# A change to a kernel

A Trainium2 kernel in Tile. Each change is traced through the code before it is run; then its result is given, and at the end why.

## The inputs

From the reference program:

~~~python
kernel_name = 'mk_decoder_postln_d1_seqx_r4_25ef60'
~~~

The reference program's inputs, by name, type and shape:

~~~text
x: float32 [32, 256, 256]
ctx_1024: float32 [32, 256, 256]
L0_attn_W_in: float32 [1024, 256]
L0_attn_b_in: float32 [1024]
L0_attn_conv_w: float32 [512, 1, 3]
L0_attn_conv_b: float32 [512]
L0_attn_W_x: float32 [96, 512]
L0_attn_W_dt: float32 [512, 64]
L0_attn_b_dt: float32 [512]
L0_attn_A_log: float32 [512, 16]
L0_attn_W_out: float32 [256, 512]
L0_attn_b_out: float32 [256]
L0_xattn_w_q: float32 [256, 256]
L0_xattn_b_q: float32 [256]
L0_xattn_w_k: float32 [256, 256]
L0_xattn_b_k: float32 [256]
L0_xattn_w_v: float32 [256, 256]
L0_xattn_b_v: float32 [256]
L0_xattn_w_o: float32 [256, 256]
L0_xattn_b_o: float32 [256]
L0_ffn_w1: float32 [8, 256, 704]
L0_ffn_w3: float32 [8, 256, 704]
L0_ffn_w2: float32 [8, 704, 256]
~~~

## The kernel

This version passes the check below. Parts that the changes do not touch are left out, as marked.

~~~python
from contextlib import ExitStack
import concourse.bass as bass
import concourse.tile as tile
from concourse import mybir
from concourse.masks import make_identity
from concourse._compat import with_exitstack
F32 = mybir.dt.float32
AF = mybir.ActivationFunctionType
ALU = mybir.AluOpType
AX = mybir.AxisListType
PSUM = bass.MemoryType.PSUM
DRAM = bass.MemoryType.DRAM
P = 128
B, L, D = 32, 256, 256
DI, NS, DTR = 512, 16, 64
NDC = DI // P
CHUNK = 64
NL = 8
DL = 16
NQ = NS // NL
GB = 2
STRIP = DL * GB
NBLK = DI // STRIP
NJ = P // STRIP
STEPS = B * NBLK
AHEAD = 3
HBUFS = 6
RING = 6
H, DK = 16, 16
NG = 4
XP = DTR + 1 + 2 * NS
E, FF = 8, 704
NFC = 6
CT = L // E
LANDING = 4.5
PATIENCE = 15.0
MARGIN = 0.5
EPS = 1e-5
class Clock:
    def __init__(self):
        self.at = {"PE": 0.0, "ACT": 0.0, "DVE": 0.0, "POOL": 0.0, "SP": 0.0}
        self.base = 0.0
        self.now = 0.0
    def spend(self, engine, us, after=0.0):
        self.at[engine] = max(self.at[engine], after, self.base) + us
        return self.at[engine] + 0.3
class Chain:
    def __init__(self, gen, lag):
        self.gen, self.lag, self.over = gen, lag, False
        self.ready, self.engine = 0.0, "SP"
    def time(self):
        t = self.ready() if callable(self.ready) else self.ready
        return t if t is None or self.engine != "DVE" else t + MARGIN
    def step(self, clock, base):
        clock.base = base
        try:
            self.ready, self.engine = next(self.gen)
        except StopIteration:
            self.over = True
def in_order(clock, chains):
    while True:
        live = [(c, c.time()) for c in chains if not c.over]
        if not live:
            return
        able = [(max(t, clock.at[c.engine]), t + c.lag, n, c) for n, (c, t) in enumerate(live)
                if t is not None]
        assert able, "no chain can go on"
        first = min(able)
        rivals = [x for x in able if x[3].engine == first[3].engine and x[0] <= first[0] + 0.15]
        start, _, _, c = min(rivals, key=lambda x: x[1:3])
        clock.now = max(clock.now, start)
        c.step(clock, start)
@with_exitstack
def decoder_kernel(ctx: ExitStack, tc: tile.TileContext, a: dict, out: bass.AP):
    nc = tc.nc
    clock = Clock()
    spend = clock.spend
    cpool = ctx.enter_context(tc.tile_pool(name="const", bufs=1))
    dram = ctx.enter_context(tc.tile_pool(name="dram", bufs=1, space=DRAM))
    ident = cpool.tile([P, P], F32, name="ident")
    make_identity(nc, ident)
    power = cpool.tile([P, 2, 1], F32, name="power")
    nc.gpsimd.memset(power, -0.5)
    x2d = dram.tile([B, L, D], F32, name="x2d")
    ph = ctx
    ph.enter_context(tc.manual_schedule())
    wp = ph.enter_context(tc.tile_pool(name="w", bufs=1))
    keep = ph.enter_context(tc.tile_pool(name="keep", bufs=1))
    unit1 = ph.enter_context(tc.tile_pool(name="unit1", bufs=1))
    unit2 = ph.enter_context(tc.tile_pool(name="unit2", bufs=2))
    unit3 = ph.enter_context(tc.tile_pool(name="unit3", bufs=3))
    esp = ph.enter_context(tc.tile_pool(name="esp", bufs=4))
    ldp = ph.enter_context(tc.tile_pool(name="ldp", bufs=AHEAD + 1))
    hp = ph.enter_context(tc.tile_pool(name="hp", bufs=HBUFS))
    small = ph.enter_context(tc.tile_pool(name="small", bufs=4))
    bcd = ph.enter_context(tc.tile_pool(name="bcd", bufs=2, space=DRAM))
    ps_bu = ph.enter_context(tc.tile_pool(name="ps_bu", bufs=1, space=PSUM))
    ps_mm = ph.enter_context(tc.tile_pool(name="ps_mm", bufs=RING, space=PSUM))
    xs, x1s, cts = {}, {}, {}
    def load_x(b):
        xs[b] = unit2.tile([P, 2, D], F32, tag="x", name=f"x_{b}")
        nc.sync.dma_start(xs[b], a["x"][b].rearrange("(t p) d -> p t d", p=P))
        xs_at[b] = clock.now + LANDING
    def load_x1(b):
        x1s[b] = unit2.tile([P, 2, D], F32, tag="x1", name=f"x1_{b}")
        nc.sync.dma_start(x1s[b], a["x"][b].rearrange("(t p) d -> p t d", p=P))
    def load_ctx(b):
        cts[b] = unit1.tile([P, 2, L], F32, tag="ctxT", name=f"ctxT_{b}")
        nc.sync.dma_start(cts[b], a["ctxT"][b].rearrange("(k p) t -> p k t", p=P))
    def weight(name, rows, cols):
        t = wp.tile([P, rows // P, cols], F32, name=name)
        nc.sync.dma_start(t, a[name].rearrange("(k p) c -> p k c", p=P))
        return t
    def column(name, cols):
        t = wp.tile([P, cols], F32, name=name)
        nc.sync.dma_start(t, a[name])
        return t
    def row(name):
        t = wp.tile([P, D], F32, name=name)
        nc.sync.dma_start(t, a[name].partition_broadcast(P))
        return t
    w_in = weight("w_in", D, 2 * DI)
    b_in = column("b_in", 2 * NDC)
    conv_w = column("conv_w", NDC * 3)
    conv_b = column("conv_b", NDC)
    w_x = wp.tile([P, NDC, XP], F32, name="w_x")
    nc.gpsimd.memset(w_x[:, :, DTR : DTR + 1], 0.0)
    src = a["w_x"].rearrange("(k p) c -> p k c", p=P)
    nc.sync.dma_start(w_x[:, :, :DTR], src[:, :, :DTR])
    nc.sync.dma_start(w_x[:, :, DTR + 1 :], src[:, :, DTR:])
    w_dt = wp.tile([DTR + 1, DI], F32, name="w_dt")
    nc.sync.dma_start(w_dt[:DTR], a["w_dt"])
    for c in range(NDC):
        src = a["b_dt"][:, c : c + 1].rearrange("p o -> o p")
        nc.sync.dma_start(w_dt[DTR:, c * P : (c + 1) * P], src)
    one = wp.tile([P, 1], F32, name="one")
    nc.gpsimd.memset(one, 0.0)
    nc.gpsimd.memset(one[DTR : DTR + 1], 1.0)
    a_neg = wp.tile([P, NJ, GB, NDC * NQ], F32, name="a_neg")
    src = a["a_log"].rearrange("(j r g) (k n) -> j g k r n", r=DL, g=GB, n=NL)
# ... lines 141 to 145 left out
    nc.scalar.activation(a_neg, a_neg, AF.Exp)
    nc.vector.tensor_scalar_mul(a_neg, a_neg, -1.0)
    b_out = row("b_out")
    w_k = weight("w_k", D, NG * P)
    b_k = column("b_k", NG)
    w_v = weight("w_v", D, D)
    w_out = weight("w_out", DI, D)
    w_q = weight("w_q", D, NG * P)
    b_q = column("b_q", NG)
    w_o = weight("w_o", D, D)
    b_o = row("b_o")
    b_v = wp.tile([P, 2, 1], F32, name="b_v")
    nc.sync.dma_start(b_v, a["b_v"].rearrange("(k p o) -> p k o", p=P, o=1))
    xpad = keep.tile([P, NDC, L + 2], F32, name="xpad")
    for i in range(2):
        nc.vector.tensor_scalar_mul(xpad[:, :, i], b_in[:, :NDC], -1.0)
    for k in range(3):
        t = small.tile([P, NDC], F32, tag="ln_st", name="tap_b")
# ... lines 164 to 166 left out
    taps = keep.tile([P, NDC * 3, P], F32, name="taps")
# ... lines 168 to 170 left out
    for i in range(3):
        t = keep.tile([P, GB, NQ, L], F32, name=f"da_{i}")
        nc.gpsimd.memset(t, 0.0)
        das.append(t)
    sel_y = keep.tile([P, GB, STRIP], F32, name="sel_y")
    nc.gpsimd.memset(sel_y, 0.0)
    for g in range(GB):
        at = sel_y[:, g].rearrange("p (r g) -> p g r", g=GB)[:, g]
        nc.gpsimd.memset(at, 1.0)
        for base, sign in ((0, 1), (NL - 1, -1)):
# ... lines 181 to 189 left out
    sel_b = keep.tile([XP - NS, NQ, P], F32, name="sel_b")
# ... lines 191 to 196 left out
        base=-DTR - 1,
# ... lines 198 to 200 left out
    v = keep.tile([P, 2, H, 32], F32, name="v")
    nc.gpsimd.memset(v, 0.0)
    nc.gpsimd.memset(v[:, :, :, DK : DK + 1], 1.0)
    mpad = keep.tile([P, 2, NG, P], F32, name="mpad")
    nc.gpsimd.memset(mpad, 0.0)
    asking = []
    free = [0.0] * RING
    def take(n, rank, t):
        asking.append(rank)
        def when():
            if len(free) < n or min(asking) < rank:
                return None
            return max(t, sorted(free)[n - 1])
        yield when, "PE"
        asking.remove(rank)
        free.sort()
        del free[:n]
    def done(n, t):
        free.extend(n * [t])
    def bank(name):
        return ps_mm.tile([P, 2 * L], F32, tag="mm", name=name)
    bv = unit1.tile([P, 2, P], F32, tag="xT", name="bv")
    nc.vector.tensor_copy(bv, b_v.to_broadcast([P, 2, P]))
    ps = bank("ps_bv")
    for k in range(2):
        nc.tensor.matmul(ps[:, :D], bv[:, k, :], w_o[:, k, :], start=(k == 0), stop=(k == 1))
    nc.vector.tensor_tensor(b_o, ps[:, :D], b_o, ALU.add)
    MM = 0.43
    EV = {1: 0.47, 2: 0.6, 4: 1.06}
    VE = {1: 0.41, 2: 0.69}
    GP = {1: 0.7, 2: 1.27, 4: 2.36}
    def layernorm(tiles, t):
        n = len(tiles)
        mv = small.tile([P, n, 2], F32, tag="ln_mv", name="ln_mv")
        for i, x in enumerate(tiles):
            st = small.tile([P, 6], F32, tag="ln_st", name="ln_st")
# ... lines 237 to 239 left out
        rstd = small.tile([P, n, 1], F32, tag="ln_rstd", name="ln_rstd")
        nc.gpsimd.tensor_scalar_add(rstd, mv[:, :, 1:2], EPS)
        nc.gpsimd.tensor_tensor(rstd, rstd, power[:, :n, :], ALU.pow)
        off = small.tile([P, n, 1], F32, tag="ln_off", name="ln_off")
# ... lines 244 to 250 left out
        return spend("ACT", 0.6 * n)
    def transposes(src):
        ps = bank("ps_tr").rearrange("p (k t n) -> p k t n", k=2, t=2)
        for k in range(2):
            for t in range(2):
                nc.tensor.transpose(ps[:, k, t, :], src[:, t, k * P : (k + 1) * P], ident)
        return ps.rearrange("p k t n -> p k (t n)"), spend("PE", 0.6)
    def product(name, lefts, rights):
        ps = bank(name).rearrange("p (j n) -> p j n", j=2)
        for j in range(2):
            terms = list(zip(lefts(j), rights(j)))
            for k, (l, r) in enumerate(terms):
                nc.tensor.matmul(ps[:, j, :], l, r, start=(k == 0), stop=(k == len(terms) - 1))
        return ps, spend("PE", 2 * len(terms) * MM)
    def biased(dst, f, bias, ps, c2, first=0):
        for c in (2 * c2, 2 * c2 + 1):
            nc.scalar.activation(
                dst[:, c], ps[:, c % 2], f, bias=bias[:, first + c : first + c + 1]
            )
        return spend("ACT", 2 * EV[1])
    xs_at, xps, dds, sress, bcds, ygs, spread, silus = {}, {}, {}, {}, {}, {}, {}, []
    gated, stored = {}, []
    def exps():
        nc.scalar.preload_act_table_set("natural_log_exp_and_others")
        spend("ACT", 1.28)
    def pre(b):
        yield from take(1, 3, xs_at[b])
        ps, t = transposes(xs.pop(b))
        yield t, "ACT"
        xT = unit1.tile([P, 2, L], F32, tag="xT", name=f"xT_{b}")
# ... lines 281 to 283 left out
        def project(m2):
            return product(
                "ps_in",
                lambda j: [w_in[:, k, (2 * m2 + j) * P : (2 * m2 + j + 1) * P] for k in range(2)],
                lambda j: [xT[:, k, :] for k in range(2)],
            )
# ... lines 290 to 298 left out
        for m2, (ps, t) in enumerate(pss):
# ... lines 300 to 305 left out
        sres = unit3.tile([P, NDC, L], F32, tag="sres", name=f"sres_{b}")
# ... lines 307 to 314 left out
        for c2 in range(2):
# ... lines 316 to 320 left out
            pss.append(ps)
            yield t - 0.3, "PE" if c2 == 0 else "ACT"
        spend("ACT", 1.28)
        u = unit1.tile([P, NDC, L], F32, tag="u", name=f"u_{b}")
        for c2 in range(2):
            t = biased(u, AF.Silu, conv_b, pss[c2], c2)
            done(1, t)
        nc.scalar.activation(sres, sres, AF.Silu)
        spend("ACT", EV[4])
        sress[b] = sres
# ... lines 331 to 333 left out
        yield from take(1, 3, t)
        ps = bank("ps_x")[:, :L]
        for k in range(NDC):
            nc.tensor.matmul(
# ... lines 338 to 340 left out
        xp = unit2.tile([P, L], F32, tag="xp", name=f"xp_{b}")
# ... lines 342 to 344 left out
        xps[b] = xp
        bcds[b] = bcd.tile([NS, L], F32, tag="bcd", name=f"bcd_{b}")
# ... lines 347 to 359 left out
        z = unit1.tile([P, NDC, L], F32, tag="delta", name=f"delta_{b}")
        e = unit1.tile([P, NDC, L], F32, tag="e", name=f"ez_{b}")
        for c2, (ps, t) in enumerate(pss):
# ... lines 363 to 367 left out
        nc.scalar.activation(e, e, AF.Exp, scale=-1.0)
        yield spend("ACT", EV[4]), "POOL"
        for h in range(2):
            cc = slice(2 * h, 2 * h + 2)
            lost = unit1.tile([P, 2, L], F32, tag="xT", name=f"lost_{b}")
            nc.gpsimd.tensor_scalar(lost, e[:, cc], 1.0, -1.0, op0=ALU.add, op1=ALU.add)
            nc.gpsimd.tensor_tensor(lost, e[:, cc], lost, ALU.subtract)
            nc.gpsimd.tensor_tensor(z[:, cc], z[:, cc], lost, ALU.add)
            yield spend("POOL", 3 * GP[2]), "POOL" if h == 0 else "ACT"
        nc.scalar.activation(e, e, AF.Ln, bias=1.0)
        yield spend("ACT", EV[4]), "POOL"
        nc.gpsimd.tensor_tensor(z, z, e, ALU.add)
# ... lines 380 to 382 left out
        dds[b] = bcd.tile([2, DI, L], F32, tag="dd", name=f"dd_{b}")
# ... lines 384 to 388 left out
        nc.sync.dma_start(dds[b][1].rearrange("(c p) t -> p c t", p=P), u)
        spread[b] = t + 3.0
    def pres():
        for b in range(B):
            yield from pre(b)
        while silus:
            silus.pop(0)()
    loads, lds_at, c_bcs, b_bcs, das_of, bus, hs = {}, {}, {}, {}, {}, {}, {}
    decayed, recurred, summable = {}, {}, {}
    h_free = [0.0] * HBUFS
    def load_step(i):
        b, k = divmod(i, NBLK)
        t = ldp.tile([P, 2, GB, L], F32, tag="ld", name=f"ld_{b}_{k}")
        for s in range(2):
            src = dds[b][s, k * STRIP : (k + 1) * STRIP].rearrange("(r g) t -> r (g t)", g=GB)
            nc.sync.dma_start(
                t[:, s].rearrange("p g t -> p (g t)"),
                src.unsqueeze(1).to_broadcast([DL, NL, GB * L]),
            )
        loads[i] = t
        lds_at[i] = clock.now + LANDING
    def load_c(b):
        t = unit2.tile([P, NQ, L], F32, tag="c_bc", name=f"c_bc_{b}")
        for q in range(NQ):
            src = bcds[b][q * NL : (q + 1) * NL]
            nc.sync.dma_start(t[:, q], src.unsqueeze(0).to_broadcast([DL, NL, L]))
        c_bcs[b] = t
    def spread_b(b):
        t = ps_bu.tile([P, NQ, L], F32, tag="b_bc", name=f"b_bc_{b}")
        xp = xps.pop(b)
        for q in range(NQ):
            nc.tensor.matmul(t[:, q, :], sel_b[:, q, :], xp[: XP - NS], start=True, stop=True)
        b_bcs[b] = t, spend("PE", NQ * MM)
# ... lines 422 to 440 left out
    def scan():
# ... lines 442 to 445 left out
        for i in range(STEPS):
# ... lines 447 to 450 left out
            yield max(lds_at[i], b_bcs[b][1], recurred.get(i - 1, 0.0) - 0.3 - MARGIN), "DVE"
            b_bc = b_bcs[b][0]
            for g in range(GB):
                if g:
                    yield t - 0.3 - MARGIN, "DVE"
                bu = ps_bu.tile([P, NQ, L], F32, tag="bu", name="bu")
                nc.vector.tensor_tensor(
                    bu, loads[i][:, 1, g].unsqueeze(1).to_broadcast([P, NQ, L]), b_bc, ALU.mult
                )
                t = spend("DVE", 0.66)
                if g == GB - 1:
                    del loads[i]
                    if k == NBLK - 1 and b + 1 < B:
                        yield t, "PE"
                        spread_b(b + 1)
                t -= 0.3 + MARGIN
                if g == 0:
                    yield lambda: (
                        max(t, decayed[i], min(h_free)) if i in decayed and h_free else None
                    ), "DVE"
                    h_free.sort()
                    del h_free[0]
                    h = hs[i] = hp.tile([P, GB, NQ, L], F32, tag="h", name="h")
                else:
                    yield t, "DVE"
                nc.vector.tensor_tensor_scan(
                    h[:, g].rearrange("p q t -> p (q t)"),
                    das_of[i][:, g].rearrange("p q t -> p (q t)"),
                    bu.rearrange("p q t -> p (q t)"),
                    0.0,
                    op0=ALU.mult,
                    op1=ALU.add,
                )
                t = spend("DVE", 1.17)
            del das_of[i]
            recurred[i] = t
    def weighted():
        for i in range(STEPS):
            yield lambda: recurred.get(i), "POOL"
            c_bc = c_bcs[i // NBLK].unsqueeze(1).to_broadcast([P, GB, NQ, L])
            nc.gpsimd.tensor_tensor(hs[i], hs[i], c_bc, ALU.mult)
            summable[i] = spend("POOL", GP[4])
    def sums():
        for i in range(NJ - 1, STEPS, NJ):
# ... lines 495 to 510 left out
            t = spend("PE", GB * NQ * MM + 0.3)
            h_free.extend(NJ * [t])
            for j in range(NJ):
                del hs[i - j]
            yield t, "DVE"
            if c == 0:
                ygs[b] = unit2.tile([P, NDC, L], F32, tag="yg", name=f"yg_{b}")
# ... lines 518 to 520 left out
            if c == NDC - 1:
                gated[b] = t
    kts, x1Ts, attended, oSs, ending = {}, {}, [], [], []
    def keys():
        for b in range(B):
            load_ctx(b)
            t0 = clock.now + LANDING
            yield lambda: max(t0, attended[-1] if b else 0.0) if len(attended) >= b else None, "PE"
            ctxT = cts.pop(b)
            kT = unit1.tile([P, NG, L], F32, tag="kT", name=f"kT_{b}")
            for g2 in range(2):
                yield from take(1, 4, t0)
                ps, t = product(
                    "ps_qk",
                    lambda j: [
                        w_k[:, k, (2 * g2 + j) * P : (2 * g2 + j + 1) * P] for k in range(2)
                    ],
                    lambda j: [ctxT[:, k, :] for k in range(2)],
                )
                yield t, "ACT"
                t = biased(kT, AF.Identity, b_k, ps, g2)
                done(1, t)
            yield from take(1, 4, t0)
            ps, t = product(
                "ps_v",
                lambda t: [ctxT[:, k, t * P : (t + 1) * P] for k in range(2)],
                lambda t: [w_v[:, k, :] for k in range(2)],
            )
            yield t, "ACT"
            nc.scalar.copy(v[:, :, :, :DK], ps.rearrange("p t (h d) -> p t h d", d=DK))
            t = spend("ACT", EV[2])
            done(1, t)
            kts[b] = kT, t
    def mixes():
        for b in range(B):
            if b >= 2:
                yield lambda: stored[b - 2] + 3.0 if len(stored) >= b - 1 else None, "SP"
            load_x1(b)
            yield clock.now + LANDING, "POOL"
            x1 = x1s[b]
            nc.gpsimd.tensor_tensor(
                x1, x1, b_out.unsqueeze(1).to_broadcast([P, 2, D]), ALU.add
            )
            spend("POOL", GP[2])
            yield lambda: gated.get(b), "PE"
            yield from take(1, 2, gated[b])
            yg = ygs.pop(b)
            ps, t = product(
                "ps_out",
                lambda t: [yg[:, k, t * P : (t + 1) * P] for k in range(NDC)],
                lambda t: [w_out[:, k, :] for k in range(NDC)],
            )
            yield t, "DVE"
            nc.vector.tensor_tensor(x1, ps, x1, ALU.add)
            t = spend("DVE", VE[2])
            done(1, t)
            t = yield from layernorm([x1[:, t, :] for t in range(2)], t)
            yield lambda: None if x1Ts else t, "PE"
            yield from take(1, 2, t)
            ps, t = transposes(x1)
            yield t, "ACT"
            x1T = unit1.tile([P, 2, L], F32, tag="x1T", name=f"x1T_{b}")
            nc.scalar.copy(x1T, ps)
            t = spend("ACT", EV[2])
            done(1, t)
            x1Ts[b] = x1T, t
            yield t, "POOL"
            nc.gpsimd.tensor_tensor(x1, x1, b_o.unsqueeze(1).to_broadcast([P, 2, D]), ALU.add)
            spend("POOL", GP[2])
    def attn(b):
        yield lambda: x1Ts[b][1] if b in x1Ts else None, "PE"
        x1, (x1T, tx) = x1s.pop(b), x1Ts[b]
        qT = unit1.tile([P, NG, L], F32, tag="qT", name=f"qT_{b}")
        for g2 in range(2):
            yield from take(1, 2, tx)
            ps, t = product(
                "ps_qk",
                lambda j: [w_q[:, k, (2 * g2 + j) * P : (2 * g2 + j + 1) * P] for k in range(2)],
                lambda j: [x1T[:, k, :] for k in range(2)],
            )
            yield t, "ACT"
            tq = biased(qT, AF.Identity, b_q, ps, g2)
            done(1, tq)
        del x1Ts[b]
        yield lambda: max(tq, kts[b][1]) if b in kts else None, "PE"
        kT = kts.pop(b)[0]
        def scores(g, left, right):
            ss = [bank("s").rearrange("p (t n) -> p t n", t=2) for _ in range(4)]
            for t in range(2):
                for j in range(4):
                    r = 32 * j
                    nc.tensor.matmul(
                        ss[j][:, t, :],
                        left[r : r + 32, g, t * P : (t + 1) * P],
                        right[r : r + 32, g, :],
                        start=True,
                        stop=True,
                    )
            return ss, spend("PE", 2 * MM + 0.5)
        t = tq
        for g in range(NG):
            yield from take(4, 2, tq)
            ss, ts = scores(g, qT, kT)
            for j, s in enumerate(ss):
                yield ts, "DVE"
                nc.vector.tensor_reduce(mpad[:, :, g, 32 * j + DK], s, AX.X, ALU.max)
                t = spend("DVE", VE[2])
                done(1, t)
        for g2 in range(2):
            yield from take(1, 2, t)
            ps = bank("ps_m").rearrange("p (j t n) -> p j t n", j=2, t=2)
            for j in range(2):
                for n in range(2):
                    nc.tensor.transpose(ps[:, j, n, :], mpad[:, n, 2 * g2 + j, :], ident)
            yield spend("PE", 0.6), "DVE"
            q2 = qT[:, 2 * g2 : 2 * g2 + 2, :]
            nc.vector.tensor_tensor(q2, q2, ps.rearrange("p j t n -> p j (t n)"), ALU.subtract)
            tq = spend("DVE", VE[2])
            done(1, tq)
        def attend(g, ess):
            oT = bank("ps_oT")[:, :L]
            for k in range(2):
                for j in range(4):
                    nc.tensor.matmul(
                        oT[32 * j : 32 * j + 32, :],
                        v[:, k, 4 * g + j, :],
                        ess[j][:, k, :],
                        start=(k == 0),
                        stop=(k == 1),
                        tile_position=(0, 32 * j),
                        skip_group_check=True,
                    )
            return oT, spend("PE", 2 * MM + 0.3)
        last, oS, te = None, None, 0.0
        for g in range(NG + 1):
            if g < NG:
                yield from take(4, 2, tq)
                ss, ts = scores(g, kT, qT)
            if g:
                yield from take(1, 0, te)
                oT, to = attend(g - 1, last)
            if g < NG:
                ess = []
                for s in ss:
                    yield ts, "ACT"
                    es = esp.tile([P, 2, L], F32, tag="es", name="es")
                    nc.scalar.activation(es, s, AF.Exp, scale=1.0 / DK**0.5)
                    ess.append(es)
                    te = spend("ACT", EV[2])
                    done(1, te)
                last = ess
            else:
                attended.append(to)
            if g:
                if g % 2:
                    yield lambda: None if oSs else to, "ACT"
                    oS = unit1.tile([P, 2, L], F32, tag="oT", name="oS")
# ... lines 678 to 685 left out
    def finishes():
        for b in range(B):
            yield from finish(b)
    def finish(b):
        att = unit1.tile([P, 2, H, DK], F32, tag="att", name=f"att_{b}")
        HH = H // 2
        for g2 in range(2):
# ... lines 693 to 702 left out
            rec = small.tile([P, 2, HH, 1], F32, tag="rec", name="rec")
# ... lines 704 to 714 left out
        ps, t = transposes(att.rearrange("p t h d -> p t (h d)"))
        yield t, "ACT"
        aT = unit1.tile([P, 2, L], F32, tag="aT", name=f"aT_{b}")
# ... lines 718 to 721 left out
        ps, t = product(
            "ps_o",
            lambda t: [aT[:, k, t * P : (t + 1) * P] for k in range(2)],
            lambda t: [w_o[:, k, :] for k in range(2)],
        )
# ... lines 727 to 734 left out
    def attns():
        for b in range(B):
            yield from attn(b)
    REST = FF - (NFC - 1) * P
    FOUR = P // CT
    LATE = 2
    UNITS = [
# ... lines 742 to 747 left out
    class Buffers:
        def __init__(self, own):
            self.own, self.units = own, []
            self.free = {"w13": [0.0, 0.0], "w2": [0.0] if own else 3 * [0.0]}
        def w13(self):
            if self.own:
                t = unit2.tile([P, 2, FF], F32, tag="w13", name="w13")
                return [t[:, k] for k in range(2)]
            return [ldp.tile([P, FF], F32, tag="ld", name="w13y") for _ in range(2)]
        def w2(self):
            if self.own:
                t = unit1.tile([P, NFC, D], F32, tag="w2", name="w2")
                return [t[:, :3], t[:, 3:]]
            return [hp.tile([P, 3, D], F32, tag="h", name="w2y") for _ in range(2)]
        def h(self, u, n):
            m = 2 * L // n
            if self.own:
                t = unit1.tile([P, 3 * m, n], F32, tag="h_ff", name=f"h_{u}")
                return [t[:, b * m : b * m + m, :] for b in range(3)]
            return [
                unit1.tile([P, m, n], F32, tag=tag, name=f"h_{tag}_{u}")
                for tag in ("u", "delta", "e")
            ]
        def x(self, u):
            pool, tag = (unit2, "xe") if self.own else (unit3, "sres")
            return pool.tile([P, 2, D], F32, tag=tag, name=f"xe_{u}")
        def xT(self, u):
            tag = "x2T" if self.own else "xT"
            return unit1.tile([P, 2, 2, P], F32, tag=tag, name=f"x2T_{u}")
    def fetches(bufs, kind):
        n = 0
        yield lambda: 0.0 if bufs.own or len(gated) == B else None, "SP"
        while todo or n < len(bufs.units):
            if n == len(bufs.units):
                bufs.units.append(todo.pop(0))
            u = bufs.units[n]
            n += 1
            for which in ("w1", "w3") if kind == "w13" else ("w2",):
                for e in sorted(set(UNITS[u][1])):
                    yield lambda: min(bufs.free[kind]) if bufs.free[kind] else None, "SP"
                    bufs.free[kind].remove(min(bufs.free[kind]))
                    if kind == "w13":
                        t = bufs.w13()
                        for k in range(2):
                            nc.sync.dma_start(t[k], a[which][e, k * P : (k + 1) * P])
                    else:
                        t = bufs.w2()
                        src = a["w2"][e, : 3 * P].rearrange("(k p) d -> p k d", p=P)
                        nc.sync.dma_start(t[0], src)
                        src = a["w2"][e, 3 * P : 5 * P].rearrange("(k p) d -> p k d", p=P)
                        nc.sync.dma_start(t[1][:, :2, :], src)
                        nc.sync.dma_start(t[1][:REST, 2, :], a["w2"][e, 5 * P :])
                    w_tiles[u, which, e] = t
                    w_at[u, which, e] = clock.now + 2 * LANDING
    def rows_of(t, u, j):
        (b, e) = UNITS[u][0][j], UNITS[u][1][j]
        return t[b : b + FOUR, CT * e : CT * (e + 1), :]
    def load_xe(bufs, u):
        xes[u] = bufs.x(u)
        for j in range(2):
            nc.sync.dma_start(xes[u][:, j, :], rows_of(x2d, u, j))
        x_at[u] = clock.now + LANDING
    def input_of(u):
        last = UNITS[u][0][1] + FOUR - 1
        return stored[last] + 3.0 if len(stored) > last else None
    def expert_unit(bufs, u, follower):
# ... lines 814 to 818 left out
        FS = [(e, f) for e in ee for f in range(NFC - 1)] + [(e, NFC - 1) for e in ee]
# ... lines 820 to 824 left out
        ps = bank("ps_xe").rearrange("p (k e n) -> p k e n", k=2, e=2)
# ... lines 826 to 831 left out
        tx = spend("ACT", EV[2])
# ... lines 833 to 848 left out
        def weights(which, b):
            need = [(u, which, FS[m_in * b + i][0]) for i in range(m_in)]
            return lambda: max(w_at[x] for x in need) if all(x in w_at for x in need) else None
        def parts(b):
            if m_in * b + m_in <= len(FS) - len(ee):
                return [(P, 0, m_in)]
            return [(P, 0, m_in - len(ee)), (REST, m_in - len(ee), m_in)]
# ... lines 856 to 871 left out
        def silu():
            for b in range(3):
                for m, i, j in parts(b):
                    nc.scalar.activation(h[b][:m, i:j, :], h[b][:m, i:j, :], AF.Silu)
            th.append(spend("ACT", 2.4))
# ... lines 877 to 931 left out
    def units(bufs):
        n = 0
        while todo or n < len(bufs.units):
            yield lambda: 0.0 if n < len(bufs.units) or not todo else None, "SP"
            if n < len(bufs.units):
                u = bufs.units[n]
                n += 1
                follower = lambda: bufs.units[n] if n < len(bufs.units) else None
                yield from expert_unit(bufs, u, follower)
    load_x(0)
    xs_at[0] = LANDING
    chains = [
# ... lines 944 to 949 left out
        Chain(finishes(), -3.0),
        Chain(pres(), 1.0),
        Chain(keys(), 1.5),
    ]
    for own in (True, False):
        bufs = Buffers(own)
        chains += [Chain(fetches(bufs, "w13"), 0.0), Chain(fetches(bufs, "w2"), 0.0)]
        chains += [Chain(units(bufs), 3.0)]
    in_order(clock, chains)
def _laid_out(i):
    import numpy as np
    def heads(w):
        p = np.zeros((H, 32) + w.shape[1:], w.dtype)
        p[:, :DK] = w.reshape((H, DK) + w.shape[1:])
        return p
    def columns(v):
        v = v.reshape(-1, P, int(np.prod(v.shape[1:], dtype=int)))
        return v.transpose(1, 0, 2).reshape(P, -1)
    b_k = heads(i["L0_xattn_b_k"])
    b_k[:, DK] = 1.0
    return {
        "x": i["x"],
        "ctxT": i["ctx_1024"].transpose(0, 2, 1),
        "w_in": i["L0_attn_W_in"].T,
        "b_in": columns(i["L0_attn_b_in"]),
        "conv_w": columns(i["L0_attn_conv_w"]),
        "conv_b": columns(i["L0_attn_conv_b"]),
        "w_x": i["L0_attn_W_x"].T,
        "w_dt": i["L0_attn_W_dt"].T,
        "b_dt": columns(i["L0_attn_b_dt"]),
        "a_log": columns(i["L0_attn_A_log"]),
        "w_out": i["L0_attn_W_out"].T,
        "b_out": i["L0_attn_b_out"],
        "w_q": heads(i["L0_xattn_w_q"]).reshape(NG * P, D).T,
        "b_q": columns(heads(i["L0_xattn_b_q"]).reshape(-1)),
        "w_k": heads(i["L0_xattn_w_k"]).reshape(NG * P, D).T,
        "b_k": columns(b_k.reshape(-1)),
        "w_v": i["L0_xattn_w_v"].T,
        "b_v": i["L0_xattn_b_v"],
        "w_o": i["L0_xattn_w_o"].T,
        "b_o": i["L0_xattn_b_o"],
        "w1": i["L0_ffn_w1"],
        "w3": i["L0_ffn_w3"],
        "w2": i["L0_ffn_w2"],
    }
def kernel(**inputs):
# ... lines 996 to 1000 left out
    for name, v in _laid_out({k: np.asarray(v) for k, v in inputs.items()}).items():
        v = np.ascontiguousarray(v)
        arrays[f"in_{name}"] = v
        aps[name] = nc.dram_tensor(
            f"in_{name}", v.shape, mybir.dt.from_np(v.dtype), kind="ExternalInput"
        ).ap()
    out = nc.dram_tensor("out", (B, L, D), F32, kind="ExternalOutput").ap()
# ... lines 1008 to 1012 left out
~~~

## The check

Each version is built for the chip and then run in the instruction-level simulator with its race detector on. The run must end, and the outputs must be finite and agree with the reference within bounds. A version can fail by a data race, a semaphore race, a deadlock, NaN or inf, wrong values, a read of memory that it has not written, or a refusal by the build. The simulator fills memory that was never written with NaN and refuses most reads of bytes that still belong to an earlier tile. Tile gives a tile its slot at its first write; tiles of one tag take their slots in the order in which the code first writes them, while other ready work may be reordered; a deadlock over slots is found when the kernel is built.

## Change 1, to the kernel above

~~~diff
--- before.py
+++ after.py
@@ -25,7 +25,7 @@
 STEPS = B * NBLK
 AHEAD = 3
 HBUFS = 6
-RING = 6
+RING = 5
 H, DK = 16, 16
 NG = 4
 XP = DTR + 1 + 2 * NS
@@ -42,8 +42,16 @@
         self.base = 0.0
         self.now = 0.0
     def spend(self, engine, us, after=0.0):
-        self.at[engine] = max(self.at[engine], after, self.base) + us
+        import sys
+        from collections import defaultdict
+        if not hasattr(self,"busy"): self.idle=defaultdict(float); self.busy=defaultdict(float)
+        st_=max(self.at[engine], after, self.base)
+        self.idle[engine,sys._getframe(1).f_lineno]+=st_-self.at[engine]
+        self.busy[engine]+=us
+        self.at[engine] = st_ + us
         return self.at[engine] + 0.3
+TR = []
+VERB = False
 class Chain:
     def __init__(self, gen, lag):
         self.gen, self.lag, self.over = gen, lag, False
@@ -64,11 +72,21 @@
             return
         able = [(max(t, clock.at[c.engine]), t + c.lag, n, c) for n, (c, t) in enumerate(live)
                 if t is not None]
+        if not able:
+            for c,t in live:
+                g=c.gen
+                while g.gi_yieldfrom is not None and hasattr(g.gi_yieldfrom,'gi_frame'): g=g.gi_yieldfrom
+                print(c.gen.gi_code.co_name,g.gi_frame.f_lineno,t)
         assert able, "no chain can go on"
         first = min(able)
         rivals = [x for x in able if x[3].engine == first[3].engine and x[0] <= first[0] + 0.15]
         start, _, _, c = min(rivals, key=lambda x: x[1:3])
         clock.now = max(clock.now, start)
+        nm_=c.gen.gi_code.co_name
+        if TR and 2540<start<2700 and nm_ in TR:
+            g=c.gen
+            while g.gi_yieldfrom is not None and hasattr(g.gi_yieldfrom,'gi_frame'): g=g.gi_yieldfrom
+            print('P',nm_,c.engine,'ready %.1f start %.1f'%(c.time(),start),'line',g.gi_frame.f_lineno)
         c.step(clock, start)
 @with_exitstack
 def decoder_kernel(ctx: ExitStack, tc: tile.TileContext, a: dict, out: bass.AP):
@@ -119,6 +137,19 @@
         t = wp.tile([P, D], F32, name=name)
         nc.sync.dma_start(t, a[name].partition_broadcast(P))
         return t
+    def heads(n):
+        w = wp.tile([P, 2, D], F32, name="w_" + n)
+        src = a["w_" + n].rearrange("(k p) (h c) -> p k h c", p=P, c=32)
+        for k in range(2):
+            dst = w[:, k].rearrange("p (h c) -> p h c", c=DK)
+            nc.sync.dma_start(dst, src[:, k, :, :DK])
+        bias = wp.tile([P, 2], F32, name="b_" + n)
+        for h in range(H):
+            r = DK * (h % 8)
+            j = 32 * (h % 4)
+            src = a["b_" + n][j : j + DK, h // 4 : h // 4 + 1]
+            nc.sync.dma_start(bias[r : r + DK, h // 8 : h // 8 + 1], src)
+        return w, bias
     w_in = weight("w_in", D, 2 * DI)
     b_in = column("b_in", 2 * NDC)
     conv_w = column("conv_w", NDC * 3)
@@ -146,12 +177,10 @@
     nc.scalar.activation(a_neg, a_neg, AF.Exp)
     nc.vector.tensor_scalar_mul(a_neg, a_neg, -1.0)
     b_out = row("b_out")
-    w_k = weight("w_k", D, NG * P)
-    b_k = column("b_k", NG)
+    w_k, b_k = heads("k")
     w_v = weight("w_v", D, D)
     w_out = weight("w_out", DI, D)
-    w_q = weight("w_q", D, NG * P)
-    b_q = column("b_q", NG)
+    w_q, b_q = heads("q")
     w_o = weight("w_o", D, D)
     b_o = row("b_o")
     b_v = wp.tile([P, 2, 1], F32, name="b_v")
@@ -201,8 +230,10 @@
     v = keep.tile([P, 2, H, 32], F32, name="v")
     nc.gpsimd.memset(v, 0.0)
     nc.gpsimd.memset(v[:, :, :, DK : DK + 1], 1.0)
-    mpad = keep.tile([P, 2, NG, P], F32, name="mpad")
-    nc.gpsimd.memset(mpad, 0.0)
+    kT = keep.tile([P, NG, L], F32, name="kT")
+    nc.gpsimd.memset(kT, 1.0)
+    qT = keep.tile([P, NG, L], F32, name="qT")
+    tops = keep.tile([P, 2, H], F32, name="tops")
     asking = []
     free = [0.0] * RING
     def take(n, rank, t):
@@ -215,6 +246,12 @@
         asking.remove(rank)
         free.sort()
         del free[:n]
+    def more(n):
+        if sum(t <= clock.now for t in free) < n or len(asking) > 1 and min(asking) < 2:
+            return 0
+        free.sort()
+        del free[:n]
+        return n
     def done(n, t):
         free.extend(n * [t])
     def bank(name):
@@ -225,7 +262,7 @@
     for k in range(2):
         nc.tensor.matmul(ps[:, :D], bv[:, k, :], w_o[:, k, :], start=(k == 0), stop=(k == 1))
     nc.vector.tensor_tensor(b_o, ps[:, :D], b_o, ALU.add)
-    MM = 0.43
+    MM = 0.47
     EV = {1: 0.47, 2: 0.6, 4: 1.06}
     VE = {1: 0.41, 2: 0.69}
     GP = {1: 0.7, 2: 1.27, 4: 2.36}
@@ -268,7 +305,7 @@
                 dst[:, c], ps[:, c % 2], f, bias=bias[:, first + c : first + c + 1]
             )
         return spend("ACT", 2 * EV[1])
-    xs_at, xps, dds, sress, bcds, ygs, spread, silus = {}, {}, {}, {}, {}, {}, {}, []
+    xs_at, xps, dds, sress, bcds, ygs, us, spread, silus = {}, {}, {}, {}, {}, {}, {}, {}, []
     gated, stored = {}, []
     def exps():
         nc.scalar.preload_act_table_set("natural_log_exp_and_others")
@@ -321,16 +358,20 @@
             pss.append(ps)
             yield t - 0.3, "PE" if c2 == 0 else "ACT"
         spend("ACT", 1.28)
-        u = unit1.tile([P, NDC, L], F32, tag="u", name=f"u_{b}")
+        u = unit2.tile([P, NDC, L], F32, tag="u", name=f"u_{b}")
         for c2 in range(2):
             t = biased(u, AF.Silu, conv_b, pss[c2], c2)
             done(1, t)
+        us[b] = u, t
         nc.scalar.activation(sres, sres, AF.Silu)
         spend("ACT", EV[4])
         sress[b] = sres
         while silus:
             silus.pop(0)()
         exps()
+    def sizes(b):
+        yield lambda: us[b][1] if b in us else None, "PE"
+        u, t = us[b]
         yield from take(1, 3, t)
         ps = bank("ps_x")[:, :L]
         for k in range(NDC):
@@ -367,13 +408,12 @@
             done(1, t)
         nc.scalar.activation(e, e, AF.Exp, scale=-1.0)
         yield spend("ACT", EV[4]), "POOL"
-        for h in range(2):
-            cc = slice(2 * h, 2 * h + 2)
-            lost = unit1.tile([P, 2, L], F32, tag="xT", name=f"lost_{b}")
-            nc.gpsimd.tensor_scalar(lost, e[:, cc], 1.0, -1.0, op0=ALU.add, op1=ALU.add)
-            nc.gpsimd.tensor_tensor(lost, e[:, cc], lost, ALU.subtract)
-            nc.gpsimd.tensor_tensor(z[:, cc], z[:, cc], lost, ALU.add)
-            yield spend("POOL", 3 * GP[2]), "POOL" if h == 0 else "ACT"
+        for c in range(NDC):
+            lost = unit1.tile([P, L], F32, tag="lost", name=f"lost_{b}")
+            nc.gpsimd.tensor_scalar(lost, e[:, c], 1.0, -1.0, op0=ALU.add, op1=ALU.add)
+            nc.gpsimd.tensor_tensor(lost, e[:, c], lost, ALU.subtract)
+            nc.gpsimd.tensor_tensor(z[:, c], z[:, c], lost, ALU.add)
+            yield spend("POOL", 3 * GP[1]), "POOL" if c < NDC - 1 else "ACT"
         nc.scalar.activation(e, e, AF.Ln, bias=1.0)
         yield spend("ACT", EV[4]), "POOL"
         nc.gpsimd.tensor_tensor(z, z, e, ALU.add)
@@ -388,8 +428,13 @@
         yield t, "SP"
         nc.sync.dma_start(dds[b][1].rearrange("(c p) t -> p c t", p=P), u)
         spread[b] = t + 3.0
+        del us[b]
+    def steps():
+        for b in range(B):
+            yield from sizes(b)
     def pres():
         for b in range(B):
+            yield lambda: 0.0 if len(us) < 2 else None, "PE"
             yield from pre(b)
         while silus:
             silus.pop(0)()
@@ -448,42 +493,46 @@
             if i + AHEAD < STEPS:
                 yield lambda: spread.get((i + AHEAD) // NBLK), "SP"
                 load_step(i + AHEAD)
+            if k==0 or VERB:
+                def where(g):
+                    while g.gi_yieldfrom is not None and hasattr(g.gi_yieldfrom,'gi_frame'): g=g.gi_yieldfrom
+                    return g.gi_frame.f_lineno if g.gi_frame else None
+                print('S',b,k,round(clock.now,1),'free',len(free),{a:round(t-clock.now,1) for a,t in clock.at.items()},[(x.gen.gi_code.co_name,where(x.gen),x.time() and round(x.time()-clock.now,1)) for x in chains if x.gen.gi_frame and not x.over],'hs',len(hs))
+            if i in (16*18,16*22):
+                if i==16*22:
+                    for e_,v_ in sorted(clock.idle.items(),key=lambda x:str(x[0])):
+                        if v_>1: print("IDLE",e_,round(v_/4,2))
+                    print('BUSY',{e_:round(v_/4,1) for e_,v_ in clock.busy.items()})
+                clock.idle.clear(); clock.busy.clear()
+            if i==STEPS-1: print('END1',clock.now)
             yield max(lds_at[i], b_bcs[b][1], recurred.get(i - 1, 0.0) - 0.3 - MARGIN), "DVE"
             b_bc = b_bcs[b][0]
-            for g in range(GB):
-                if g:
-                    yield t - 0.3 - MARGIN, "DVE"
-                bu = ps_bu.tile([P, NQ, L], F32, tag="bu", name="bu")
-                nc.vector.tensor_tensor(
-                    bu, loads[i][:, 1, g].unsqueeze(1).to_broadcast([P, NQ, L]), b_bc, ALU.mult
-                )
-                t = spend("DVE", 0.66)
-                if g == GB - 1:
-                    del loads[i]
-                    if k == NBLK - 1 and b + 1 < B:
-                        yield t, "PE"
-                        spread_b(b + 1)
-                t -= 0.3 + MARGIN
-                if g == 0:
-                    yield lambda: (
-                        max(t, decayed[i], min(h_free)) if i in decayed and h_free else None
-                    ), "DVE"
-                    h_free.sort()
-                    del h_free[0]
-                    h = hs[i] = hp.tile([P, GB, NQ, L], F32, tag="h", name="h")
-                else:
-                    yield t, "DVE"
-                nc.vector.tensor_tensor_scan(
-                    h[:, g].rearrange("p q t -> p (q t)"),
-                    das_of[i][:, g].rearrange("p q t -> p (q t)"),
-                    bu.rearrange("p q t -> p (q t)"),
-                    0.0,
-                    op0=ALU.mult,
-                    op1=ALU.add,
-                )
-                t = spend("DVE", 1.17)
-            del das_of[i]
-            recurred[i] = t
+            bu = ps_bu.tile([P, GB, NQ, L], F32, tag="bu", name="bu")
+            nc.vector.tensor_tensor(
+                bu,
+                loads[i][:, 1].unsqueeze(2).to_broadcast([P, GB, NQ, L]),
+                b_bc.unsqueeze(1).to_broadcast([P, GB, NQ, L]),
+                ALU.mult,
+            )
+            t = spend("DVE", 1.23)
+            if k == NBLK - 1 and b + 1 < B:
+                yield t, "PE"
+                spread_b(b + 1)
+            t -= 0.3 + MARGIN
+            yield lambda: max(t, decayed[i], min(h_free)) if i in decayed and h_free else None, "DVE"
+            del loads[i]
+            h_free.sort()
+            del h_free[0]
+            h = hs[i] = hp.tile([P, GB, NQ, L], F32, tag="h", name="h")
+            nc.vector.tensor_tensor_scan(
+                h.rearrange("p g q t -> p (g q t)"),
+                das_of.pop(i).rearrange("p g q t -> p (g q t)"),
+                bu.rearrange("p g q t -> p (g q t)"),
+                0.0,
+                op0=ALU.mult,
+                op1=ALU.add,
+            )
+            recurred[i] = spend("DVE", 2.29)
     def weighted():
         for i in range(STEPS):
             yield lambda: recurred.get(i), "POOL"
@@ -508,7 +557,7 @@
                             tile_position=(0, 32 * j),
                             skip_group_check=True,
                         )
-            t = spend("PE", GB * NQ * MM + 0.3)
+            t = spend("PE", GB * NQ * MM + 0.1)
             h_free.extend(NJ * [t])
             for j in range(NJ):
                 del hs[i - j]
@@ -521,25 +570,31 @@
             if c == NDC - 1:
                 gated[b] = t
     kts, x1Ts, attended, oSs, ending = {}, {}, [], [], []
+    def spread_heads(dst, flat):
+        for g in range(NG):
+            for j in range(4):
+                h = 4 * g + j
+                r = DK * (h % 8)
+                nc.sync.dma_start(dst[32 * j : 32 * j + DK, g, :], flat[r : r + DK, h // 8, :])
     def keys():
         for b in range(B):
             load_ctx(b)
             t0 = clock.now + LANDING
             yield lambda: max(t0, attended[-1] if b else 0.0) if len(attended) >= b else None, "PE"
             ctxT = cts.pop(b)
-            kT = unit1.tile([P, NG, L], F32, tag="kT", name=f"kT_{b}")
-            for g2 in range(2):
-                yield from take(1, 4, t0)
-                ps, t = product(
-                    "ps_qk",
-                    lambda j: [
-                        w_k[:, k, (2 * g2 + j) * P : (2 * g2 + j + 1) * P] for k in range(2)
-                    ],
-                    lambda j: [ctxT[:, k, :] for k in range(2)],
-                )
-                yield t, "ACT"
-                t = biased(kT, AF.Identity, b_k, ps, g2)
-                done(1, t)
+            yield from take(1, 4, t0)
+            ps, t = product(
+                "ps_qk",
+                lambda j: [w_k[:, k, j * P : (j + 1) * P] for k in range(2)],
+                lambda j: [ctxT[:, k, :] for k in range(2)],
+            )
+            yield t, "ACT"
+            flat = unit1.tile([P, 2, L], F32, tag="k_flat", name=f"k_flat_{b}")
+            tk = biased(flat, AF.Identity, b_k, ps, 0)
+            done(1, tk)
+            yield tk, "SP"
+            spread_heads(kT, flat)
+            tk = clock.now + LANDING
             yield from take(1, 4, t0)
             ps, t = product(
                 "ps_v",
@@ -550,7 +605,7 @@
             nc.scalar.copy(v[:, :, :, :DK], ps.rearrange("p t (h d) -> p t h d", d=DK))
             t = spend("ACT", EV[2])
             done(1, t)
-            kts[b] = kT, t
+            kts[b] = max(t, tk)
     def mixes():
         for b in range(B):
             if b >= 2:
@@ -590,53 +645,61 @@
     def attn(b):
         yield lambda: x1Ts[b][1] if b in x1Ts else None, "PE"
         x1, (x1T, tx) = x1s.pop(b), x1Ts[b]
-        qT = unit1.tile([P, NG, L], F32, tag="qT", name=f"qT_{b}")
-        for g2 in range(2):
-            yield from take(1, 2, tx)
-            ps, t = product(
-                "ps_qk",
-                lambda j: [w_q[:, k, (2 * g2 + j) * P : (2 * g2 + j + 1) * P] for k in range(2)],
-                lambda j: [x1T[:, k, :] for k in range(2)],
-            )
-            yield t, "ACT"
-            tq = biased(qT, AF.Identity, b_q, ps, g2)
-            done(1, tq)
+        yield from take(1, 2, tx)
+        ps, t = product(
+            "ps_qk",
+            lambda j: [w_q[:, k, j * P : (j + 1) * P] for k in range(2)],
+            lambda j: [x1T[:, k, :] for k in range(2)],
+        )
+        yield t, "ACT"
+        flat = unit1.tile([P, 2, L], F32, tag="q_flat", name=f"q_flat_{b}")
+        tq = biased(flat, AF.Identity, b_q, ps, 0)
+        done(1, tq)
+        yield tq, "SP"
+        spread_heads(qT, flat)
+        tq = clock.now + LANDING
         del x1Ts[b]
-        yield lambda: max(tq, kts[b][1]) if b in kts else None, "PE"
-        kT = kts.pop(b)[0]
-        def scores(g, left, right):
-            ss = [bank("s").rearrange("p (t n) -> p t n", t=2) for _ in range(4)]
+        yield lambda: max(tq, kts[b]) if b in kts else None, "PE"
+        def scores(heads, left, right, n):
+            ss = [bank("s").rearrange("p (t n) -> p t n", t=2) for _ in heads]
             for t in range(2):
-                for j in range(4):
-                    r = 32 * j
+                for h, s in zip(heads, ss):
+                    g, r = h // 4, 32 * (h % 4)
                     nc.tensor.matmul(
-                        ss[j][:, t, :],
-                        left[r : r + 32, g, t * P : (t + 1) * P],
-                        right[r : r + 32, g, :],
+                        s[:, t, :],
+                        left[r : r + n, g, t * P : (t + 1) * P],
+                        right[r : r + n, g, :],
                         start=True,
                         stop=True,
                     )
-            return ss, spend("PE", 2 * MM + 0.5)
-        t = tq
-        for g in range(NG):
-            yield from take(4, 2, tq)
-            ss, ts = scores(g, qT, kT)
-            for j, s in enumerate(ss):
+            return ss, spend("PE", 2 * MM + 0.2)
+        h = 0
+        while h < H:
+            yield from take(2, 2, tq)
+            n = 2 + more(2 if h % 4 == 0 else 0)
+            ss, ts = scores(range(h, h + n), qT, kT, DK)
+            for s in ss:
                 yield ts, "DVE"
-                nc.vector.tensor_reduce(mpad[:, :, g, 32 * j + DK], s, AX.X, ALU.max)
+                nc.vector.tensor_reduce(tops[:, :, h], s, AX.X, ALU.max)
                 t = spend("DVE", VE[2])
                 done(1, t)
-        for g2 in range(2):
-            yield from take(1, 2, t)
-            ps = bank("ps_m").rearrange("p (j t n) -> p j t n", j=2, t=2)
-            for j in range(2):
-                for n in range(2):
-                    nc.tensor.transpose(ps[:, j, n, :], mpad[:, n, 2 * g2 + j, :], ident)
-            yield spend("PE", 0.6), "DVE"
-            q2 = qT[:, 2 * g2 : 2 * g2 + 2, :]
-            nc.vector.tensor_tensor(q2, q2, ps.rearrange("p j t n -> p j (t n)"), ALU.subtract)
-            tq = spend("DVE", VE[2])
-            done(1, tq)
+                h += 1
+        yield from take(1, 2, t)
+        ps = bank("ps_m")[: 2 * H, :P]
+        nc.tensor.transpose(ps, tops.rearrange("p t h -> p (t h)"), ident)
+        yield spend("PE", 0.2), "ACT"
+        rows = unit1.tile([2 * H, P], F32, tag="rows", name=f"rows_{b}")
+        nc.scalar.activation(rows, ps, AF.Identity, scale=-1.0)
+        t = spend("ACT", 0.35)
+        done(1, t)
+        yield t, "SP"
+        for t in range(2):
+            for g in range(NG):
+                for j in range(4):
+                    h = t * H + 4 * g + j
+                    r = 32 * j + DK
+                    nc.sync.dma_start(qT[r : r + 1, g, t * P : (t + 1) * P], rows[h : h + 1, :])
+        tq = clock.now + LANDING
         def attend(g, ess):
             oT = bank("ps_oT")[:, :L]
             for k in range(2):
@@ -650,17 +713,18 @@
                         tile_position=(0, 32 * j),
                         skip_group_check=True,
                     )
-            return oT, spend("PE", 2 * MM + 0.3)
+            return oT, spend("PE", 2 * MM + 0.15)
         last, oS, te = None, None, 0.0
         for g in range(NG + 1):
-            if g < NG:
-                yield from take(4, 2, tq)
-                ss, ts = scores(g, kT, qT)
-            if g:
-                yield from take(1, 0, te)
-                oT, to = attend(g - 1, last)
-            if g < NG:
-                ess = []
+            ess = []
+            while g < NG and len(ess) < 4:
+                yield from take(2, 2, tq)
+                n = 2 + more(0 if ess else 2)
+                h = 4 * g + len(ess)
+                ss, ts = scores(range(h, h + n), kT, qT, DK + 1)
+                if g and not ess:
+                    yield from take(1, 0, te)
+                    oT, to = attend(g - 1, last)
                 for s in ss:
                     yield ts, "ACT"
                     es = esp.tile([P, 2, L], F32, tag="es", name="es")
@@ -668,8 +732,10 @@
                     ess.append(es)
                     te = spend("ACT", EV[2])
                     done(1, te)
-                last = ess
-            else:
+            last, before = ess, last
+            if g == NG:
+                yield from take(1, 2, te)
+                oT, to = attend(g - 1, before)
                 attended.append(to)
             if g:
                 if g % 2:
@@ -766,7 +832,7 @@
                 return [t[:, b * m : b * m + m, :] for b in range(3)]
             return [
                 unit1.tile([P, m, n], F32, tag=tag, name=f"h_{tag}_{u}")
-                for tag in ("u", "delta", "e")
+                for tag in ("delta", "e", "k_flat")
             ]
         def x(self, u):
             pool, tag = (unit2, "xe") if self.own else (unit3, "sres")
@@ -937,6 +1003,7 @@
                 u = bufs.units[n]
                 n += 1
                 follower = lambda: bufs.units[n] if n < len(bufs.units) else None
+                print('unit',u,'at',round(clock.now,1), len(recurred)/16)
                 yield from expert_unit(bufs, u, follower)
     load_x(0)
     xs_at[0] = LANDING
@@ -949,6 +1016,7 @@
         Chain(attns(), -3.0),
         Chain(finishes(), -3.0),
         Chain(pres(), 1.0),
+        Chain(steps(), 0.5),
         Chain(keys(), 1.5),
     ]
     for own in (True, False):
@@ -956,6 +1024,7 @@
         chains += [Chain(fetches(bufs, "w13"), 0.0), Chain(fetches(bufs, "w2"), 0.0)]
         chains += [Chain(units(bufs), 3.0)]
     in_order(clock, chains)
+    print('END2',clock.at)
 def _laid_out(i):
     import numpy as np
     def heads(w):
~~~

### Trace

1. The diff, hunk by hunk.
 - `RING` goes 6 to 5, so `ps_mm` has one bank fewer. `spend`, `in_order`, `scan` and `units` gain bookkeeping and prints.
 - `heads(n)` loads compact `w_k`/`w_q` as [P,2,256] and biases as [P,2].
 - `kT`, `qT` and `tops` become fixed tiles in `keep`, and `mpad` goes.
 - `more(n)` takes extra banks. `MM` and other time estimates change.
 - `pre` is split into `pre` and `sizes`. Tag `u` moves to `unit2`, `lost` gets its own tag, and `us` gates.
 - `scan` uses one `bu` of [P,GB,NQ,L] and one scan per step.
 - `keys`/`attn` go through `k_flat`/`q_flat` and DMA. Maxima go through `tops`, one transpose and `rows`.
 - Scores come in twos or fours. Shared FF `h` uses tags `delta`, `e`, `k_flat`.

2. PSUM. `bu` is 2·2·256·4 = 4096 bytes, two banks. `b_bc` is 2·256·4 = 2048, one bank. `ps_mm` has five. The sum is 8 banks, the Trainium skill's PSUM size, so it fits exactly.

3. Operands of the new `tensor_tensor`. `loads[i][:, 1]` is [P,GB,L] in SBUF, and `unsqueeze(2)` repeats it over NQ. `b_bc` is the only PSUM input, and the output is fp32 in PSUM. The Trainium skill's PSUM page allows VectorE at most one PSUM tensor input and 4-byte writes; both hold. In the scan, `h` and `das` are SBUF and `bu` is the one PSUM input. The free patterns have three dimensions at most.

4. Does one scan across g leak state? The order is (g,q,t), 1024 elements. Formerly 0.0 seeded each g; now element (g=1,q=0,t=0) follows (0,1,255). The reset needs `da` at t=0 to be zero for g=1 as well. `nc.gpsimd.memset(t, 0.0)` covers the whole [P,GB,NQ,L] tile. The old scan already ran through q=0 to q=1 for both g and needed that zero at q=1. The lines of `decays` are left out; whether they leave t=0 alone at q=0 is not printed. The printed memset treats all four segments alike, and nothing printed contradicts a reset.

5. Lifetimes in `scan`. `load_step(i+3)` runs at step i, so i..i+3 are live, four slots against `AHEAD + 1` = 4. `del loads[i]` now stands after the `decayed[i]` wait, so the decay's read is already written. `spread_b(b + 1)` comes after `bu` of the last block (k=15) has read the old `b_bc`. `xps[b+1]` exists, because `load_step` for block 0 of b+1 waited on `spread`, which `sizes` sets last.

6. `heads`. `w_k` is [256,512]. With c=32 it has 16 heads, and the first 16 columns of each go to columns 16h..16h+15, filling all 256. Bias h=0 goes from rows 0..15, col 0 to bias[0:16,0]. h=5 goes from rows 32..47, col 1 to bias[80:96,0]. h=15 goes from rows 96..111, col 3 to bias[112:128,1]. All 128×2 entries are written. The names are distinct (`w_k`, `w_q`, `b_k`, `b_q`). Does sharing the local variable `w` collide in a pool of one buffer? `weight` likewise makes many live tiles under the variable `t` with explicit names, so the explicit name distinguishes them.

7. Spread. `flat` column 16h+c sits at chunk h//8, partition 16(h%8)+c. `spread_heads` copies `flat[r : r + DK, h // 8, :]` to `dst[32 * j : 32 * j + DK, g, :]`. h=0 lands at rows 0..15 of g=0, h=9 (r=16, chunk 1) at rows 32..47 of g=2, and h=15 at rows 96..111 of g=3. This matches the scores' `g, r = h // 4, 32 * (h % 4)`.

8. Is unwritten `qT` read? It has no memset. The first pass uses n=16, rows r..r+15, all spread. The second uses n=17, and row r+16 comes from `rows`: 2·4·4 = 32 DMAs covering every j, g and t half. Row r+16 of `kT` is 1.0 from `memset(kT, 1.0)`, and no DMA overwrites it. Rows 17..31 are never operands. The suspicion closes on the `r : r + n` slice.

9. Maxima. Each `tensor_reduce` writes `tops[:, :, h]` for h=0..15. The [128,32] transpose gives partition t·16+h. ACT negates into `rows`, and the DMA takes row `t * H + 4 * g + j` to query half t. The product therefore adds −max times 1, as the old subtraction did through row 16. Signs and scale agree. The loop reuses `t` and `h`, but `tq` is reassigned afterwards and the later h is set afresh.

10. Fixed `kT`/`qT` across b. `keys(b)` writes `kT` only when `len(attended) >= b`, so all score reads of b−1 are already written. `attn(b)` waits for `kts[b]`, set after the spread. Reuse is ordered by program order plus Tile's dependencies.

11. Banks in `attn`. `take(2)` plus `more(2)` gives at most 4, and then `take(1, 0, te)` makes 5, equal to `RING`. `more(0)` always returns 0. A chain holding one bank and wanting another could meet four scores plus a waiting `oT` and trip `no chain can go on`. The takes in `pre`, `expert_unit` and `finish` that would decide it are partly left out. `more` takes only when two banks are already free, which lessens the pressure. Open, not shown to fail.

12. `es` has four slots. `attend(g - 1, last)` is written before the new `es` of group g, so the readers of the four old tiles come first. At g=4, `last, before = ess, last` hands group 3 to `attend`.

13. `pre`/`sizes`. `us` holds at most two entries by `len(us) < 2`, and `u` has two slots. `del us[b]` follows the DMA of `u`. `delta`, `e` and `lost` are used by `sizes` alone until the FF. `pre`'s printed Silu run to `exps()` has no yield, so no Exp gets between.

14. Tag `k_flat` in the shared FF. h is m·n = 512 floats, 2 KiB, and fits. Could a unit take the slot before `k_flat_31`, with the unit's later ACT work behind that write? Shared fetches start at `len(gated) == B`, then need weights (9 µs) and input. `keys(31)` needs only `attended` of b=30, whose mixing began a whole scan of 16 steps earlier, above 56 µs of DVE. The order is likely safe; it rests on the clock.

15. SBUF: weights −4 KiB, `mpad` −4, `u` +4, `lost` +1, flats +4, `rows` and `tops` about +0.6. Growth is under 2 KiB, so the sum is skipped.

16. Prints. `chains` is bound before `in_order` runs `scan`; `x.time()` only evaluates lambdas; `TR` is empty.

17. Weighing. No certain fault was found. The riskiest new access is the 17-row read of the un-memset `qT`, closed by the `rows` DMAs and `r : r + n`. What remains are bank or slot stalls over `RING = 5` and `k_flat`, and the hidden `decays` zero. The forecast is a pass.

Verdict before the run: it passes the check (chance of passing: 77 in 100).

### Result

The version deadlocked.

~~~text
DeadlockException: Deadlock detected!
Tile k_flat_30_25480 (needed by I-25481, InstActivation from kernel.py::304) is waiting for a slot of tag 'k_flat' of pool 'unit1' (bufs=1); all of that tag's slots are held by h_k_flat_24_25309.
If the tiles on a line above must be live at the same time, raise bufs= for their tag or give some of them another tag.
  line 1077, in kernel: with tile.TileContext(nc) as tc:
~~~

## Trying a fix

The message says that `k_flat_30`, written by `biased` for the keys, waits for the only `k_flat` slot, held by `h_k_flat_24`, the hidden buffer of a shared expert unit. Change 1 set this off by replacing `"u"` with `"k_flat"` in `Buffers.h`. Shared fetches open at `len(gated) == B`, which ends the scans, not the keys: `keys` waits for `len(attended) >= b`, and attention may lag several sequences. Step 14 considered only b = 31 and took that lag to be safe. A later access of unit 24's hidden buffer then likely stands behind work that waits for the key write on the in-order ScalarE, closing the cycle. The buffer needs a tag whose use is over by then. `u` is one: `gated[31]` needs every `spread`, set after the last printed read of `u`.

~~~diff
--- before.py
+++ after.py
@@ -832,6 +832,6 @@
                 return [t[:, b * m : b * m + m, :] for b in range(3)]
             return [
-                unit1.tile([P, m, n], F32, tag=tag, name=f"h_{tag}_{u}")
-                for tag in ("delta", "e", "k_flat")
+                pool.tile([P, m, n], F32, tag=tag, name=f"h_{tag}_{u}")
+                for pool, tag in ((unit2, "u"), (unit1, "delta"), (unit1, "e"))
             ]
         def x(self, u):
~~~

All three shared buffers now sit on tags that only `pre` and `sizes` use, and both are done with them once all sequences are gated, so the keys keep `k_flat` to themselves. A hidden buffer takes 2·256·4 = 2048 bytes and a `u` slot 4096, so SBUF does not grow. Two `u` slots alternate between units. The remaining risk is a second fault behind the deadlock: the left-out zero in `decays`, or another stall at the tail. Chance of passing: 85 in 100.

The patched version passed the check.

The run confirms that the deadlock is gone and that no second fault lay behind it for the check; the patched version was not run on a chip. The patch cures the fault and adds no wait to the keys. Apart from the tag in `Buffers.h`, it gives up no part of the change: `RING = 5`, the compact heads and the single scan stay. The message names the slot and its holder, but not the access of `h_k_flat_24` that stands behind the key write. Much of `expert_unit` is left out, so which access this is is not shown. A wait in `fetches` for all the keys would be another place to mend, untried.

## Why change 1 failed

The rule, from the message, is that a tile waits until its tag has a free slot. With one slot and accesses written in a fixed order, the holder's last access has to stand where it can run before the newcomer's first write.

Before the change, `Buffers.h` borrowed `u`, `delta` and `e`, which `pre` alone wrote for each sequence. The gate of the shared fetches implies that those writes have been emitted, because the last scan waits on the last `spread`. In the printed lines it implies nothing about `keys`, which follows attention. `input_of` asks only for `stored` of the unit's own sequences.

On a chip. The build stops while the instructions are being ordered, so no program exists and nothing reaches a chip.

The trace in hindsight. Step 14 found the hazard and closed it on a guess: "The order is likely safe; it rests on the clock." It counted from the time when mixing could begin, but `gated[30]` is only the earliest start for that sequence's `ps_out` product: `mixes` also waits on `stored[b - 2] + 3.0` and on free banks, and after the product until `x1Ts` is empty. The nine microseconds of weight loading order nothing.

The question that decides it is whether `len(gated) == B` implies that the last earlier writer of each borrowed tag has been emitted. It does for `delta` and `e`, through `spread`; it does not for `k_flat`.

Step 17 kept `k_flat` among what remained, but named the `qT` read as the riskiest. The patched version leaves `RING`, open in step 11, and the scan's reset, open in step 4, as the change had them, and it passed.

To carry over. When a late phase borrows a tag with few slots under manual scheduling, check that the gate opening that phase implies that every user of the tag from the earlier phases has already been emitted, or else that each holder's last access is written where it can run before the first write that waits for its slot; a time estimate ensures neither.
